# A change to a kernel

A Trainium2 kernel in raw Bass. Each change is traced through the code before it is run; then its result is given, and at the end why.

## The inputs

From the reference program:

~~~python
kernel_name = 'mk_adaln_ffn_d2_seqx_r4_0f5260'
~~~

The reference program's inputs, by name, type and shape:

~~~text
x: float32 [32, 64, 512]
cond_2048: float32 [32, 512]
L0_cond_coupling: float32 [512, 512]
L0_cond_bias: float32 [512]
L0_ffn_w1: float32 [2048, 512]
L0_ffn_w2: float32 [512, 2048]
L1_cond_W_emb: float32 [512, 1024]
L1_cond_b_emb: float32 [1024]
L1_cond_g_norm: float32 [512]
L1_cond_W_qkv: float32 [512, 1536]
L1_cond_g_q: float32 [32]
L1_cond_g_k: float32 [32]
L1_cond_W_out: float32 [512, 512]
L1_ffn_weight: bfloat16 [512, 512]
L1_ffn_bias: bfloat16 [512]
~~~

## The kernel

This version passes the check below. Parts that the changes do not touch are left out, as marked.

~~~python
import concourse.bass as bass
from concourse import mybir
from contextlib import ExitStack
def linear_terms(h, eps, beta, rates):
    def add(*terms):
        out = {}
        for k, d in terms:
            for name, v in d.items():
                out[name] = out.get(name, 0.0) + k * v
        return out
    q = [{"q": 1.0}] + [{f"z{s}": rates[s - 2]} for s in (2, 3, 4)]
    p = [{"p": 1.0}]
    for s in range(3):
        step = rates[s] * eps
        p.append(add((1.0, p[0]), (step, q[s]), (-step * beta, p[s])))
    p_next = add((-1 / 3, p[0]), (1 / 3, p[1]), (2 / 3, p[2]), (1 / 3, p[3]),
                 (rates[3] * eps, q[3]), (-rates[3] * eps * beta, p[3]))
    rest1 = add((-1.0, p[0]))
    rest2 = add((1 / rates[1], q[0]), (-1.0, p[1]))
    rest3 = add((1 / rates[2], q[0]), (-1.0, p[2]))
    rest4 = add((-1 / 3, q[0]), (1 / 3, q[1]), (2 / 3, q[2]), (-rates[3], p[3]))
    return rest1, rest2, rest3, rest4, p_next
def reservoir_ffn_attention_kernel(nc, x, cond, cond_T, coupling_T, bias, w1_T, w2_T, W_emb, b_emb, g_norm,
                                   W_qkv, g_q, g_k, W_out, wf_T, bf, out):
    f32, bf16, f8 = mybir.dt.float32, mybir.dt.bfloat16, mybir.dt.float8e4
    ALU, ACT, AX = mybir.AluOpType, mybir.ActivationFunctionType, mybir.AxisListType.X
    B, T, N = x.shape
    F = w1_T.shape[1]
    P = 128
    J = P // B
    NJ = N // J
    KC = N // P
    FC = F // P
    TS = P // B
    G = T // TS
    STAGES = 4
    SLOTS = TS * STAGES
    D = g_q.shape[0]
    HEADS = N // D
    HR = P // D
    PAIRS = B // 2
    H, EPSILON, ALPHA, BETA, CLAMP = 0.01, 0.08, 0.7, 0.8, 20.0
    SHIFT = ALPHA / BETA
    RATE = [H / 2, H / 2, H, H / 6]
    LIN1, LIN2, LIN3, LIN4, PNEXT = linear_terms(H, EPSILON, BETA, RATE)
    LIFT = [1 + 1 / RATE[0], 1.0, 1.0, 1 + 1 / (3 * RATE[3])]
    IN_SCALE = [1.0, RATE[0], RATE[1], RATE[2]]
    ROUND = 12582912.0
    ROOT_N, ROOT_F = float(N) ** 0.5, float(F) ** 0.5
    x1_dram = nc.dram_tensor("x1_dram", [B, T, N], f32, kind="Internal").ap()
    v_dram = nc.dram_tensor("v_dram", [B, T, N], f32, kind="Internal").ap()
    ctx = ExitStack()
    with ctx:
        def sb(name, shape, dt=f32):
            return ctx.enter_context(nc.sbuf_tensor(name, shape, dt))
        def sem(name):
            return ctx.enter_context(nc.semaphore(name))
        W_c = sb("W_c", [P, KC, N])
        big = sb("big", [P, 16384])
        QT = big[:, 0:8192].rearrange("p (c b t) -> p c b t", c=KC, b=B)
        KT = big[:, 8192:16384].rearrange("p (c b t) -> p c b t", c=KC, b=B)
# ... lines 62 to 66 left out
        oT = wo[:, :].rearrange("p (c t) -> p c t", c=KC)
        W_x = sb("W_x", [P, KC, 3 * N])
        W_o = W_c
# ... lines 70 to 73 left out
        ones = sb("ones", [P, P])
        round_c = sb("round_c", [P, 1])
        half, minus_half = sb("half", [P, 1]), sb("minus_half", [P, HEADS])
        bias_N = sb("bias_N", [P, NJ])
        drive_raw, drive = sb("drive_raw", [P, TS, NJ]), sb("drive", [P, TS, NJ])
        q_ring = sb("q_ring", [P, TS, NJ])
        q_raw, p_raw, p_st = sb("q_raw", [P, NJ]), sb("p_raw", [P, NJ]), sb("p_st", [P, NJ])
        z = [None, None] + [sb(f"z{s}", [P, NJ]) for s in (2, 3, 4)]
# ... lines 82 to 85 left out
        lin3a, lin4a, p_a = sb("lin3a", [P, NJ]), sb("lin4a", [P, NJ]), sb("p_a", [P, NJ])
        q_tok, x_tok = sb("q_tok", [P, N]), sb("x_tok", [P, N])
        junk_q, junk_h, junk_x = (sb(n, [P, N], bf16) for n in ("junk_q", "junk_h", "junk_x"))
        y_q = sb("y_q", [P, N])
        r1 = sb("r1", [P, N], bf16)
        r1T = sb("r1T", [P, KC, P], bf16)
        h = sb("h", [P, F])
        cond4 = h[:, N:2 * N]
        r2 = sb("r2", [P, F], bf16)
        hT = sb("hT", [P, FC, P], bf16)
        x1, x2 = sb("x1", [P, N]), sb("x2", [P, N])
        x2T = sb("x2T", [P, KC, P])
        qk_sq = sb("qk_sq", [P, 2, N])
        qk_n = sb("qk_n", [P, N])
        v_tok = sb("v_tok", [P, N])
        ada_scale, ada_shift = sb("ada_scale", [P, N]), sb("ada_shift", [P, N])
        gain_q, gain_k = sb("gain_q", [P, 1]), sb("gain_k", [P, 1])
        small = sb("small", [P, 256])
        ss_q, mx_q, norm_q = small[:, 0:1], small[:, 1:2], small[:, 2:3]
# ... lines 105 to 113 left out
        y_max, y_scale, out_scale = small[:, 50:51], small[:, 51:52], small[:, 52:53]
        y_maxes = small[:, 160:176]
# ... lines 116 to 118 left out
        PT = at_rest[:, 0:1024].rearrange("p (g t) -> p g t", t=P)
        qk_pair = [at_rest[:, 1024 * (1 + m):1024 * (2 + m)].rearrange("p (w c t) -> p w c t", w=2, c=KC) for m in range(2)]
        expo = [at_rest[:, 1024 * (3 + m):1024 * (4 + m)].rearrange("p (g k) -> p g k", k=T) for m in range(2)]
        v_pair = [at_rest[:, 5120 + 512 * m:5632 + 512 * m].rearrange("p (b c f) -> p b c f", b=2, c=2) for m in range(2)]
        o_n = qk_n
        y_q8 = h[:, :].bitcast(f8).rearrange("p (c t) -> p c t", c=KC)
        x1_in, y_out = [q_tok, x_tok], [v_tok, x2]
        y_b = [r2[:, 0:N], r2[:, N:2 * N]]
        row_max, row_recip = sb("row_max", [P, HEADS]), sb("row_recip", [P, 2, HEADS // 2])
        PS = ctx.enter_context(nc.psum_tensor("PS", [P, 8, 512], f32))
        ic = PS[:, 0, 0:NJ]
        ps_up = [PS[:, 1, :], PS[:, 2, :]]
        ps_down = PS[:, 2, :]
        ps_T3, ps_T4 = PS[:, 3, :], PS[:, 4, :]
        ps_T3b, ps_T4b = PS[:, 3, :].bitcast(bf16), PS[:, 4, :].bitcast(bf16)
        ps_qkv = [PS[:, 5, :], PS[:, 6, :], PS[:, 7, :]]
        names = """ld_coupling ld_state ld_bias ld_w1 ld_w2 ld_emb ld_cond ld_bemb ld_gnorm ld_wqkv ld_gains
# ... lines 136 to 142 left out
            h_sumsq h_absmax h_total h_norm h_scale h_rounded h_quant hT_ps hT_ready down_ready
            x1_ready x1_sumsq x1_var x1_rms x2_scaled x2_ready x2T_ps x2T_ready qkv_ready
            qk_squared qk_sumsq qk_var qk_rms qk_normed qkT_ps qkT_done v_ready
            pair_loaded0 pair_loaded1 logits_ready max_ready shifted exp_ready PT_ps PT_ready o_ps recip_ready
            o_ready oT_ps oT_done wout_ps y_done ymax_step ymax_ps y_factor yq_ready f_ps f_bf f_bias f_done
            x1_loaded0 x1_loaded1 stored0 stored1 passed""".split()
        S = {n: sem(n) for n in names}
        def at(n, level, per, c):
            return n * per + (c - level * per)
        def wait(eng, name, value):
            if isinstance(value, int) and value <= 0:
                return
            eng.wait_ge(S[name], value)
        def hold(eng, *pairs):
            for name, value in pairs:
                wait(eng, name, value)
            eng.sem_inc(S["passed"], 1)
        block = ctx.enter_context(nc.Block())
        def run_groups(eng, group):
            for n in range(3):
                group(n, n)
            with eng.Fori(3, G - 1) as i:
                group(i, 3)
            for n in range(G - 1, G + 3):
                group(n, n)
        def parts(kind):
            return kind < G, kind == G - 1, 1 <= kind <= G, 2 <= kind <= G + 1, 3 <= kind <= G + 2
        def step_of(n, t):
            return n * TS + t
        def slot_of(n, s):
            return n * SLOTS + s
        def load_pair(sp, a, m):
            for w, src in enumerate((QT, KT)):
                sp.dma_start(qk_pair[m][:, w, :, :].rearrange("p c (b t) -> p c b t", b=2),
                             src[:, :, bass.ds(a * 2, 2), :]).then_inc(S[f"pair_loaded{m}"], 16)
            for e in range(2):
                for b in range(2):
                    sp.dma_start(v_pair[m][T * e:T * e + T, b, :, :],
                                 v_dram[bass.ds(a * 2 + b, 1), :, :].rearrange(
                                     "o t (c e f) -> (o t) c e f", e=2, f=P)[:, :, e, :]
                                 ).then_inc(S[f"pair_loaded{m}"], 16)
        x1_rows = x1_dram.rearrange("(a b) t n -> a (b t) n", b=2)
        out_rows = out.rearrange("(a b) t n -> a (b t) n", b=2)
        @block.sync
        def _(sp):
# ... lines 188 to 213 left out
            def group(n, kind):
                rec, last, up, down, att = parts(kind)
                if rec and not last:
                    hold(sp, ("drive_ready", n + 1))
                    for j in range(J):
                        sp.dma_start(drive_raw[B * j:B * j + B, :, :],
                                     x[:, bass.ds(n * TS + TS, TS), NJ * j:NJ * j + NJ]).then_inc(S["drive_loaded"], 16)
                if down:
                    hold(sp, ("x1_ready", at(n, 2, 1, 0)))
                    for t in range(TS):
                        sp.dma_start(x_tok[B * t:B * t + B, :],
                                     x[:, bass.ds(n * TS + (t - 2 * TS), 1), :].rearrange("b t d -> (b t) d")
                                     ).then_inc(S["x_loaded"], 16)
                def gather(t):
                    hold(sp, ("q_clipped", step_of(n, t + 1)))
                    for j in range(J):
                        sp.dma_start(q_tok[B * t:B * t + B, NJ * j:NJ * j + NJ],
                                     q_ring[B * j:B * j + B, t, :]).then_inc(S["q_gathered"], 16)
                if att:
                    hold(sp, ("v_ready", at(n, 3, 1, 1)))
                    for t in range(TS):
                        sp.dma_start(v_dram[:, bass.ds(n * TS + (t - 3 * TS), 1), :].rearrange("b t d -> (b t) d"),
                                     v_tok[B * t:B * t + B, :]).then_inc(S["v_stored"], 16)
                if rec:
                    hold(sp, ("q_rounded", at(n, 1, 1, 1)), ("q_absmax", at(n, 1, 1, 1)))
                    gather(0)
                if down:
                    hold(sp, ("x1_ready", at(n, 2, 1, 1)))
                    for t in range(TS):
                        sp.dma_start(x1_dram[:, bass.ds(n * TS + (t - 2 * TS), 1), :].rearrange("b t d -> (b t) d"),
                                     x1[B * t:B * t + B, :]).then_inc(S["x1_stored"], 16)
                if rec:
                    for t in range(1, TS):
                        gather(t)
            run_groups(sp, group)
            wait(sp, "ic_ready", G * SLOTS)
            sp.dma_start(W_o[:, :, :], W_out.rearrange("(c p) n -> p c n", p=P)).then_inc(S["ld_wout"], 16)
            sp.wait_ge(S["qkT_done"], 2 * G)
            sp.wait_ge(S["v_stored"], 16 * TS * G)
            for m in range(2):
                load_pair(sp, m, m)
            with sp.Fori(0, PAIRS // 2 - 1) as i:
                for m in range(2):
                    hold(sp, ("o_ps", i * 2 + (m + 1)))
                    load_pair(sp, i * 2 + (m + 2), m)
            sp.wait_ge(S["x1_stored"], 16 * TS * G)
            def load_x1(a, m):
                sp.dma_start(x1_in[m][:, :], x1_rows[bass.ds(a, 1), :, :].rearrange("a p n -> (a p) n")
                             ).then_inc(S[f"x1_loaded{m}"], 16)
            def store_out(a, m):
                hold(sp, ("f_done", a + 1))
                sp.dma_start(out_rows[bass.ds(a, 1), :, :].rearrange("a p n -> (a p) n"),
                             y_out[m][:, :]).then_inc(S[f"stored{m}"], 16)
# ... lines 267 to 277 left out
        def _(pool):
            nc.gpsimd.memset(ident[:, :], 0.0).then_inc(S["consts_zero"], 1)
            nc.gpsimd.memset(ident_b[:, :], 0.0).then_inc(S["consts_zero"], 1)
            nc.gpsimd.memset(ones[:, :], 1.0).then_inc(S["consts_ready"], 1)
            nc.gpsimd.memset(half[:, :], 0.5).then_inc(S["consts_ready"], 1)
            nc.gpsimd.memset(minus_half[:, :], -0.5).then_inc(S["consts_ready"], 1)
            nc.gpsimd.memset(round_c[:, :], ROUND).then_inc(S["consts_ready"], 1)
            pool.wait_ge(S["consts_zero"], 2)
            for m in (ident, ident_b):
                nc.gpsimd.affine_select(out=m[:, :], in_=m[:, :], compare_op=ALU.not_equal, fill=1.0, base=0,
                                        pattern=[[-1, P]], channel_multiplier=1).then_inc(S["consts_ready"], 1)
            pool.wait_ge(S["ld_bias"], 16 * J)
            nc.gpsimd.tensor_scalar(bias_N[:, :], bias_N[:, :], -SHIFT, None, ALU.add).then_inc(S["bias_shifted"], 1)
            pool.wait_ge(S["bias_shifted"], 1)
            pool.wait_ge(S["consts_ready"], 6)
            def add_bias():
                nc.gpsimd.tensor_tensor(drive[:, :, :], drive_raw[:, :, :],
                                        bias_N[:, :].unsqueeze(1).broadcast_to([P, TS, NJ]),
                                        ALU.add).then_inc(S["drive_ready"], 1)
            pool.wait_ge(S["drive_loaded"], 16 * J)
            add_bias()
            OPS = 15
# ... lines 300 to 305 left out
                    def op(ins):
                        ins.then_inc(S["pool_rec"], 1)
                    def times(dst, src, k):
                        op(nc.gpsimd.tensor_scalar(dst[:, :], src, float(k), 0.0, ALU.mult, ALU.add))
                    def plus(dst, a, b):
                        return nc.gpsimd.tensor_tensor(dst[:, :], a[:, :], b[:, :], ALU.add)
# ... lines 312 to 372 left out
                        nc.gpsimd.tensor_tensor(rms_qk[:, hs], var_qk[:, hs], minus_half[:, :], ALU.pow
                                                ).then_inc(S["qk_rms"], 1)
            run_groups(pool, group)
        @block.scalar
        def _(act):
            act.wait_ge(S["qT_ready"], 1)
            nc.scalar.activation(tanhT[:, :], qT[:, :], ACT.Tanh).then_inc(S["tanh_ready"], 1)
# ... lines 380 to 392 left out
                def round_h(level, c):
                    wait(act, "h_scale", at(n, level, 6, 6))
                    hc = h[:, N * c:N * c + N]
                    nc.scalar.activation(hc, hc, ACT.Identity, scale=k_h[4], bias=round_c[:, :]
                                         ).then_inc(S["h_rounded"], 1)
                def gelu(c):
                    wait(act, "up_ready", at(n, 1, 4, c + 1))
                    wait(act, "h_quant", at(n, 1, 2, 0))
                    nc.scalar.activation(h[:, N * c:N * c + N], ps_up[c % 2], ACT.Gelu, scale=k_q[5]
                                         ).then_inc(S["gelu_done"], 1)
                def square_h(c):
                    wait(act, "gelu_done", at(n, 1, 4, c + 1))
                    wait(act, "h_sumsq", at(n, 1, 4, c))
                    wait(act, "h_total", at(n, 1, 2, 0))
                    nc.scalar.activation(junk_h[:, :], h[:, N * c:N * c + N], ACT.Square, accum_out=ss_h[:, c:c + 1]
                                         ).then_inc(S["h_sumsq"], 1)
# ... lines 409 to 455 left out
                                             scale=RATE[s % STAGES] if s % STAGES < 3 else 1.0
                                             ).then_inc(S["tanh_ready"], 1)
            run_groups(act, group)
            with act.Fori(0, PAIRS // 2) as i:
                for m in range(2):
                    a1 = i * 2 + (m + 1)
                    wait(act, "shifted", a1)
                    nc.scalar.activation(expo[m][:, :, :], expo[m][:, :, :], ACT.Exp).then_inc(S["exp_ready"], 1)
                    wait(act, "PT_ps", a1)
                    nc.scalar.activation(PT[:, 4:8, :], PS[:, 5, :].rearrange("p (g t) -> p g t", g=4), ACT.Copy
                                         ).then_inc(S["PT_ready"], 1)
                    wait(act, "oT_ps", a1)
                    nc.scalar.activation(oT[:, :, bass.ds((i * 2 + m) * P, P)],
                                         ps_T4.rearrange("p (c t) -> p c t", c=KC), ACT.Copy).then_inc(S["oT_done"], 1)
            act.wait_ge(S["y_factor"], 4)
            for c in (2, 3):
                nc.scalar.activation(y_q8[:, c, :], oT[:, c, :], ACT.Copy, scale=y_scale, saturate=False).then_inc(S["yq_ready"], 1)
            with act.Fori(0, PAIRS // 2) as i:
                for m in range(2):
                    wait(act, "f_ps", i * 2 + (m + 1))
                    wait(act, "f_bias", i * 2 + m)
                    nc.scalar.activation(y_b[m], PS[:, m, :], ACT.Copy, scale=out_scale).then_inc(S["f_bf"], 1)
        @block.vector
        def _(dve):
# ... lines 480 to 484 left out
            def drives(t):
                nc.vector.scalar_tensor_tensor(out=v1[:, :], in0=p_st[:, :], scalar=LIN1["p"], in1=drive[:, t, :],
                                               op0=ALU.mult, op1=ALU.add).then_inc(S["v1_ready"], 1)
                nc.vector.scalar_tensor_tensor(out=v2[:, :], in0=p_st[:, :], scalar=LIN2["p"], in1=drive[:, t, :],
                                               op0=ALU.mult, op1=ALU.add).then_inc(S["v2_ready"], 1)
# ... lines 490 to 527 left out
            def scales(name, k, mx, norm, root, mean, base):
                nc.vector.tensor_scalar(k[0], norm, 1e-12, 1.0 / root, ALU.max, ALU.mult).then_inc(S[name], 1)
                wait(dve, name, base + 1)
                nc.vector.reciprocal(k[1], k[0]).then_inc(S[name], 1)
                wait(dve, name, base + 2)
                nc.vector.tensor_scalar(k[2], mx, k[1], 1e-5, ALU.mult, ALU.max).then_inc(S[name], 1)
                wait(dve, name, base + 3)
                nc.vector.reciprocal(k[3], k[2]).then_inc(S[name], 1)
                nc.vector.tensor_scalar(k[5], k[2], 1.0 / 127, mean, ALU.mult, ALU.mult).then_inc(S[name], 1)
                wait(dve, name, base + 4)
                nc.vector.tensor_scalar(k[4], k[3], 127.0, k[1], ALU.mult, ALU.mult).then_inc(S[name], 1)
            def group(n, kind):
                rec, last, up, down, att = parts(kind)
                def clip_q(to, count):
                    nc.vector.tensor_scalar(q_ring[:, to, :], q_raw[:, :], CLAMP, -CLAMP, ALU.min, ALU.max
                                            ).then_inc(S["q_clipped"], 1)
                    wait(dve, "q_clipped", count)
# ... lines 545 to 603 left out
                def ternary_input(c):
                    wait(dve, "h_rounded", at(n, 2, 4, 2 * c + 2))
                    wait(dve, "hT_ps", at(n, 2, 2, 0))
                    cs = slice(F // 2 * c, F // 2 * (c + 1))
                    nc.vector.tensor_scalar(r2[:, cs], h[:, cs], -ROUND, None, ALU.add).then_inc(S["h_quant"], 1)
                def keep_hT(c):
                    wait(dve, "hT_ps", at(n, 2, 2, c + 1))
                    wait(dve, "down_ready", at(n, 2, 1, 0))
                    nc.vector.tensor_copy(hT[:, FC // 2 * c:FC // 2 * (c + 1), :],
                                          (ps_T3b, ps_T4b)[c].rearrange("p (c t) -> p c t", c=FC // 2)
                                          ).then_inc(S["hT_ready"], 1)
                def head_sums(w):
                    wait(dve, "qk_squared", at(n, 3, 2, w + 1))
                    wait(dve, "qk_var", at(n, 3, 2, 0))
                    nc.vector.tensor_reduce(ss_qk[:, HEADS * w:HEADS * w + HEADS],
                                            qk_sq[:, w, :].rearrange("p (h d) -> p h d", d=D), AX, ALU.add
                                            ).then_inc(S["qk_sumsq"], 1)
                def head_norm(w):
                    wait(dve, "qk_rms", at(n, 3, 2, w + 1))
                    wait(dve, "qkT_ps", at(n, 3, 2, w))
                    nc.vector.tensor_tensor(qk_n[:, :].rearrange("p (h d) -> p h d", d=D),
                                            ps_qkv[w].rearrange("p (h d) -> p h d", d=D),
                                            rms_qk[:, HEADS * w:HEADS * w + HEADS].unsqueeze(2).broadcast_to([P, HEADS, D]),
                                            ALU.mult).then_inc(S["qk_normed"], 1)
# ... lines 628 to 698 left out
            def soften(a1, m):
                logits = PS[:, 0:4, 0:256].rearrange("p r (c k) -> p r c k", k=T)
                wait(dve, "logits_ready", a1)
                nc.vector.tensor_reduce(row_max[:, :].rearrange("p (r c) -> p r c", c=KC), logits, AX, ALU.max
                                        ).then_inc(S["max_ready"], 1)
                wait(dve, "max_ready", a1)
                wait(dve, "PT_ps", a1 - 2)
                nc.vector.tensor_tensor(expo[m][:, :, :].rearrange("p (r c) k -> p r c k", c=KC), logits,
                                        row_max[:, :].rearrange("p (r c) -> p r c", c=KC).unsqueeze(3
                                            ).broadcast_to([P, HR, KC, T]), ALU.subtract).then_inc(S["shifted"], 1)
            def finish(i, m):
                a1 = i * 2 + (m + 1)
                wait(dve, "PT_ps", a1)
                wait(dve, "o_ps", i * 2 + m)
                nc.vector.tensor_copy(PT[:, 0:4, :], PS[:, 4, :].rearrange("p (g t) -> p g t", g=4)
                                      ).then_inc(S["PT_ready"], 1)
                wait(dve, "o_ps", a1)
                nc.vector.reciprocal(row_recip[:, :, :], PS[:, 6:8, 256:256 + 8]).then_inc(S["recip_ready"], 1)
                wait(dve, "recip_ready", a1)
                wait(dve, "oT_ps", i * 2 + m)
                for e in range(2):
                    nc.vector.tensor_tensor(
                        o_n[:, :].rearrange("p (c e r d) -> p c e r d", e=2, r=HR, d=D)[:, :, e, :, :],
                        PS[:, 6 + e, 0:256].rearrange("p (c r d) -> p c r d", r=HR, d=D),
                        row_recip[:, e, :].rearrange("p (c r) -> p c r", r=HR).unsqueeze(3).broadcast_to([P, 2, HR, D]),
                        ALU.mult).then_inc(S["o_ready"], 1)
            soften(1, 0)
            with dve.Fori(0, PAIRS // 2 - 1) as i:
                soften(i * 2 + 2, 1)
                finish(i, 0)
                soften(i * 2 + 3, 0)
                finish(i, 1)
            soften(PAIRS, 1)
            finish(PAIRS // 2 - 1, 0)
            finish(PAIRS // 2 - 1, 1)
            for k in range(4):
                for c in range(KC):
                    dve.wait_ge(S["wout_ps"], k * KC + KC)
                    blk = oT[:, c, 512 * k:512 * k + 512]
                    nc.vector.tensor_tensor(blk, PS[:, 4 * (k % 2) + c, :], blk, ALU.add).then_inc(S["y_done"], 1)
                    dve.wait_ge(S["y_done"], k * KC + c + 1)
                    nc.vector.tensor_reduce(y_maxes[:, k * KC + c:k * KC + c + 1], blk, AX, ALU.max,
                                            apply_absolute_value=True).then_inc(S["ymax_step"], 1)
            dve.wait_ge(S["ymax_step"], 16)
            nc.vector.tensor_reduce(y_max, y_maxes, AX, ALU.max).then_inc(S["ymax_step"], 1)
            dve.wait_ge(S["ymax_ps"], 1)
            nc.vector.tensor_reduce(top[:, 1:2], PS[0:1, 0, 0:P], AX, ALU.max).then_inc(S["ymax_step"], 1)
            dve.wait_ge(S["ymax_ps"], 2)
            nc.vector.tensor_scalar(y_max, PS[:, 1, 0:1], 1e-6, None, ALU.max).then_inc(S["y_factor"], 1)
            dve.wait_ge(S["y_factor"], 1)
            nc.vector.reciprocal(y_scale, y_max).then_inc(S["y_factor"], 1)
            nc.vector.tensor_scalar(out_scale, y_max, wf_max, None, ALU.mult).then_inc(S["y_factor"], 1)
            dve.wait_ge(S["y_factor"], 3)
            nc.vector.tensor_scalar(y_maxes, y_maxes, 1.0, None, ALU.mult).then_inc(S["y_factor"], 1)
            for c in (0, 1):
                nc.vector.tensor_scalar(y_q8[:, c, :], oT[:, c, :], y_scale, None, ALU.mult, saturate=False).then_inc(S["yq_ready"], 1)
            dve.wait_ge(S["ld_bf"], 16)
            with dve.Fori(0, PAIRS // 2) as i:
                for m in range(2):
# ... lines 758 to 765 left out
        def _(pe):
            def mm(o, a, b, start, stop):
                return nc.tensor.matmul(o, a, b, start=start, stop=stop)
# ... lines 769 to 787 left out
                def couple(s):
                    wait(pe, "tanh_ready", slot_of(n, s + 1))
                    for c in range(KC):
                        for j in range(J):
                            m = mm(ic[B * j:B * j + B, :], tanhT[:, B * c:B * c + B], W_c[:, c, NJ * j:NJ * j + NJ],
                                   c == 0, c == KC - 1)
                    m.then_inc(S["ic_ready"], 1)
                def transpose_h(k):
                    wait(pe, "h_quant", at(n, 2, 2, k + 1))
                    if k == 0:
                        wait(pe, "qkT_done", at(n, 4, 2, 2))
                    else:
                        wait(pe, "x2T_ready", at(n, 2, 1, 0))
                    for c in range(FC // 2):
                        f = FC // 2 * k + c
                        m = nc.tensor.transpose((ps_T3b, ps_T4b)[k][:, P * c:P * c + P], r2[:, P * f:P * f + P],
                                                ident_b[:, :])
                    m.then_inc(S["hT_ps"], 1)
                def down_part(k):
                    if k == 0:
                        wait(pe, "w_ready", 2)
                        wait(pe, "gelu_done", at(n, 2, 4, 4))
                        wait(pe, "hT_ready", at(n, 2, 2, 1))
                    if k == 2:
                        wait(pe, "hT_ready", at(n, 2, 2, 2))
                    for c in range(4 * k, 4 * k + 4):
                        m = mm(ps_down, hT[:, c, :], w2_q[:, c, :], c == 0, c == FC - 1)
                    if k == 3:
                        m.then_inc(S["down_ready"], 1)
                def up_part(c):
                    if c == 0:
                        wait(pe, "w_ready", 2)
                        wait(pe, "r1T_ready", at(n, 1, 1, 1))
                    wait(pe, "gelu_done", at(n, 1, 4, c - 1))
                    if c == 1 and down:
                        wait(pe, "x1_ready", at(n, 2, 1, 1))
                    for k in range(KC):
                        m = mm(ps_up[c % 2], r1T[:, k, :], w1_q[:, k, N * c:N * c + N], k == 0, k == KC - 1)
                    m.then_inc(S["up_ready"], 1)
                def project(level, k):
                    w, c = divmod(k, KC)
                    if c == 0:
                        wait(pe, "x2T_ready", at(n, level, 1, 1))
                        if w < 2:
                            wait(pe, "qk_normed", at(n, level, 2, w + 1 - 2))
                        else:
                            wait(pe, "v_ready", at(n, level, 1, 0))
                    m = mm(ps_qkv[w], x2T[:, c, :], W_x[:, c, N * w:N * w + N], c == 0, c == KC - 1)
                    if c == KC - 1:
                        m.then_inc(S["qkv_ready"], 1)
# ... lines 838 to 873 left out
                        project(2, 2 * (s - 12))
                        project(2, 2 * (s - 12) + 1)
            run_groups(pe, group)
            def logits(a, i, m):
                wait(pe, f"pair_loaded{m}", i * 96 + 96)
                wait(pe, "shifted", a)
                for c in range(KC):
                    for b in range(2):
                        for r in range(HR):
                            mmr = mm(PS[T * b:T * b + T, r, T * c:T * c + T],
                                     qk_pair[m][D * r:D * r + D, 0, c, T * b:T * b + T],
                                     qk_pair[m][D * r:D * r + D, 1, c, T * b:T * b + T], True, True)
                mmr.then_inc(S["logits_ready"], 1)
            def weighted(a, i, m):
                wait(pe, "exp_ready", a + 1)
                wait(pe, "oT_done", a)
                wait(pe, "PT_ready", a * 2)
                for r in range(HR):
                    for c in range(2):
                        g = 2 * r + c
                        t = nc.tensor.transpose(PS[:, 4 + g // 4, P * (g % 4):P * (g % 4) + P],
                                                expo[m][:, KC * r + 2 * c:KC * r + 2 * c + 2, :].rearrange("p a k -> p (a k)"),
                                                ident[:, :])
                t.then_inc(S["PT_ps"], 1)
                hold(pe, ("PT_ready", a * 2 + 2), ("o_ready", a * 2))
                for r in range(HR):
                    for c in range(2):
                        g = 2 * r + c
                        for e in range(2):
                            for b in range(2):
                                pr, pc = slice(T * e, T * e + T), slice(T * b, T * b + T)
                                mm(PS[pc, 6 + e, P * c + D * r:P * c + D * r + D], PT[pr, g, pc],
                                   v_pair[m][pr, b, c, D * r:D * r + D], True, True)
                                o = mm(PS[pc, 6 + e, 256 + HR * c + r:257 + HR * c + r], PT[pr, g, pc],
                                       ones[pr, 0:1], True, True)
                o.then_inc(S["o_ps"], 1)
                wait(pe, "o_ready", a * 2 + 2)
                for c in range(KC):
                    t = nc.tensor.transpose(ps_T4[:, P * c:P * c + P], o_n[:, P * c:P * c + P], ident[:, :])
                t.then_inc(S["oT_ps"], 1)
            logits(0, 0, 0)
            with pe.Fori(0, PAIRS // 2 - 1) as i:
                logits(i * 2 + 1, i, 1)
                weighted(i * 2, i, 0)
                logits(i * 2 + 2, i + 1, 0)
                weighted(i * 2 + 1, i, 1)
            logits(PAIRS - 1, PAIRS // 2 - 1, 1)
            weighted(PAIRS - 2, PAIRS // 2 - 1, 0)
            weighted(PAIRS - 1, PAIRS // 2 - 1, 1)
            pe.wait_ge(S["oT_done"], PAIRS)
            pe.wait_ge(S["ld_wout"], 16)
            for k in range(4):
                for c in range(KC):
                    if k >= 2:
                        pe.wait_ge(S["y_done"], (k - 2) * KC + c + 1)
                    for kk in range(KC):
                        m = mm(PS[:, 4 * (k % 2) + c, :], W_o[:, kk, P * c:P * c + P], oT[:, kk, 512 * k:512 * k + 512],
                               kk == 0, kk == KC - 1)
                    m.then_inc(S["wout_ps"], 1)
            pe.wait_ge(S["ymax_step"], 17)
            mm(PS[0:1, 0, 0:P], y_max, ident[:, :], True, True).then_inc(S["ymax_ps"], 1)
            pe.wait_ge(S["ymax_step"], 18)
            mm(PS[:, 1, 0:1], ones[0:1, :], top[:, 1:2], True, True).then_inc(S["ymax_ps"], 1)
            pe.wait_ge(S["yq_ready"], 4)
            pe.wait_ge(S["wf_step"], 5)
# ... lines 939 to 945 left out
def kernel(**inputs):
# ... lines 947 to 950 left out
    def laid(name):
        a = _np.asarray(inputs[name])
        return _np.ascontiguousarray(a)
    def turned(name):
        return _np.ascontiguousarray(_np.asarray(inputs[name]).T)
# ... lines 956 to 963 left out
    for name, a in given:
        arrays[f"in_{name}"] = a
        args.append(nc.dram_tensor(f"in_{name}", a.shape, _mybir.dt.from_np(a.dtype), kind="ExternalInput").ap())
    out = nc.dram_tensor("out_y", given[0][1].shape, _mybir.dt.float32, kind="ExternalOutput").ap()
# ... lines 968 to 971 left out
~~~

## The check

Each version is built for the chip and then run in the instruction-level simulator with its race detector on. The run must end, and the outputs must be finite and agree with the reference within bounds. A version can fail by a data race, a semaphore race, a deadlock, NaN or inf, wrong values, a read of memory that it has not written, or a refusal by the build. The simulator fills memory that was never written with NaN and refuses most reads of bytes that still belong to an earlier tile.

## Change 1, to the kernel above

~~~diff
--- before.py
+++ after.py
@@ -39,6 +39,7 @@
     HEADS = N // D
     HR = P // D
     PAIRS = B // 2
+    BLOCKS = PAIRS // 4
     H, EPSILON, ALPHA, BETA, CLAMP = 0.01, 0.08, 0.7, 0.8, 20.0
     SHIFT = ALPHA / BETA
     RATE = [H / 2, H / 2, H, H / 6]
@@ -75,7 +76,13 @@
         round_c = sb("round_c", [P, 1])
         half, minus_half = sb("half", [P, 1]), sb("minus_half", [P, HEADS])
         bias_N = sb("bias_N", [P, NJ])
-        drive_raw, drive = sb("drive_raw", [P, TS, NJ]), sb("drive", [P, TS, NJ])
+        arena = sb("arena", [P, 8192])
+        yT = arena[:, :].rearrange("p (c t) -> p c t", c=KC)
+        taken = [0]
+        def carve(words):
+            taken[0] += words
+            return arena[:, taken[0] - words:taken[0]]
+        drive_raw, drive = (carve(TS * NJ).rearrange("p (t n) -> p t n", t=TS) for _ in range(2))
         q_ring = sb("q_ring", [P, TS, NJ])
         q_raw, p_raw, p_st = sb("q_raw", [P, NJ]), sb("p_raw", [P, NJ]), sb("p_st", [P, NJ])
         z = [None, None] + [sb(f"z{s}", [P, NJ]) for s in (2, 3, 4)]
@@ -86,19 +93,19 @@
         lin3a, lin4a, p_a = sb("lin3a", [P, NJ]), sb("lin4a", [P, NJ]), sb("p_a", [P, NJ])
         q_tok, x_tok = sb("q_tok", [P, N]), sb("x_tok", [P, N])
         junk_q, junk_h, junk_x = (sb(n, [P, N], bf16) for n in ("junk_q", "junk_h", "junk_x"))
-        y_q = sb("y_q", [P, N])
+        y_q = carve(N)
         r1 = sb("r1", [P, N], bf16)
         r1T = sb("r1T", [P, KC, P], bf16)
-        h = sb("h", [P, F])
+        h = carve(F)
         cond4 = h[:, N:2 * N]
-        r2 = sb("r2", [P, F], bf16)
-        hT = sb("hT", [P, FC, P], bf16)
+        r2 = carve(F // 2).bitcast(bf16)
+        hT = carve(F // 2).bitcast(bf16).rearrange("p (c t) -> p c t", c=FC)
         x1, x2 = sb("x1", [P, N]), sb("x2", [P, N])
-        x2T = sb("x2T", [P, KC, P])
-        qk_sq = sb("qk_sq", [P, 2, N])
+        x2T = carve(N).rearrange("p (c t) -> p c t", c=KC)
+        qk_sq = carve(2 * N).rearrange("p (w n) -> p w n", w=2)
         qk_n = sb("qk_n", [P, N])
         v_tok = sb("v_tok", [P, N])
-        ada_scale, ada_shift = sb("ada_scale", [P, N]), sb("ada_shift", [P, N])
+        ada_scale, ada_shift = carve(N), carve(N)
         gain_q, gain_k = sb("gain_q", [P, 1]), sb("gain_k", [P, 1])
         small = sb("small", [P, 256])
         ss_q, mx_q, norm_q = small[:, 0:1], small[:, 1:2], small[:, 2:3]
@@ -121,9 +128,11 @@
         expo = [at_rest[:, 1024 * (3 + m):1024 * (4 + m)].rearrange("p (g k) -> p g k", k=T) for m in range(2)]
         v_pair = [at_rest[:, 5120 + 512 * m:5632 + 512 * m].rearrange("p (b c f) -> p b c f", b=2, c=2) for m in range(2)]
         o_n = qk_n
-        y_q8 = h[:, :].bitcast(f8).rearrange("p (c t) -> p c t", c=KC)
+        y_q8 = big[:, 0:2048].bitcast(f8).rearrange("p (c t) -> p c t", c=KC)
         x1_in, y_out = [q_tok, x_tok], [v_tok, x2]
-        y_b = [r2[:, 0:N], r2[:, N:2 * N]]
+        y_b = [big[:, 2048:2304].bitcast(bf16), big[:, 2304:2560].bitcast(bf16)]
+        VD = D + 1
+        v_ones = sb("v_ones", [P, 2, 2 * 2 * HR, VD])
         row_max, row_recip = sb("row_max", [P, HEADS]), sb("row_recip", [P, 2, HEADS // 2])
         PS = ctx.enter_context(nc.psum_tensor("PS", [P, 8, 512], f32))
         ic = PS[:, 0, 0:NJ]
@@ -143,7 +152,7 @@
             h_sumsq h_absmax h_total h_norm h_scale h_rounded h_quant hT_ps hT_ready down_ready
             x1_ready x1_sumsq x1_var x1_rms x2_scaled x2_ready x2T_ps x2T_ready qkv_ready
             qk_squared qk_sumsq qk_var qk_rms qk_normed qkT_ps qkT_done v_ready
-            pair_loaded0 pair_loaded1 logits_ready max_ready shifted exp_ready PT_ps PT_ready o_ps recip_ready
+            qk_loaded0 qk_loaded1 v_loaded0 v_loaded1 ones_ready v_ones_ready logits_ready max_ready shifted exp_ready PT_ps PT_ready o_ps recip_ready
             o_ready oT_ps oT_done wout_ps y_done ymax_step ymax_ps y_factor yq_ready f_ps f_bf f_bias f_done
             x1_loaded0 x1_loaded1 stored0 stored1 passed""".split()
         S = {n: sem(n) for n in names}
@@ -165,22 +174,28 @@
                 group(i, 3)
             for n in range(G - 1, G + 3):
                 group(n, n)
+        def run_pairs(eng, block_of_pairs):
+            block_of_pairs(0, 0)
+            with eng.Fori(1, BLOCKS - 1) as i:
+                block_of_pairs(i, 1)
+            block_of_pairs(BLOCKS - 1, BLOCKS - 1)
         def parts(kind):
             return kind < G, kind == G - 1, 1 <= kind <= G, 2 <= kind <= G + 1, 3 <= kind <= G + 2
         def step_of(n, t):
             return n * TS + t
         def slot_of(n, s):
             return n * SLOTS + s
-        def load_pair(sp, a, m):
+        def load_qk(sp, a, m):
             for w, src in enumerate((QT, KT)):
                 sp.dma_start(qk_pair[m][:, w, :, :].rearrange("p c (b t) -> p c b t", b=2),
-                             src[:, :, bass.ds(a * 2, 2), :]).then_inc(S[f"pair_loaded{m}"], 16)
+                             src[:, :, bass.ds(a * 2, 2), :]).then_inc(S[f"qk_loaded{m}"], 16)
+        def load_v(sp, a, m):
             for e in range(2):
                 for b in range(2):
                     sp.dma_start(v_pair[m][T * e:T * e + T, b, :, :],
                                  v_dram[bass.ds(a * 2 + b, 1), :, :].rearrange(
                                      "o t (c e f) -> (o t) c e f", e=2, f=P)[:, :, e, :]
-                                 ).then_inc(S[f"pair_loaded{m}"], 16)
+                                 ).then_inc(S[f"v_loaded{m}"], 16)
         x1_rows = x1_dram.rearrange("(a b) t n -> a (b t) n", b=2)
         out_rows = out.rearrange("(a b) t n -> a (b t) n", b=2)
         @block.sync
@@ -251,11 +266,14 @@
             sp.wait_ge(S["qkT_done"], 2 * G)
             sp.wait_ge(S["v_stored"], 16 * TS * G)
             for m in range(2):
-                load_pair(sp, m, m)
+                load_qk(sp, m, m)
+                load_v(sp, m, m)
             with sp.Fori(0, PAIRS // 2 - 1) as i:
                 for m in range(2):
-                    hold(sp, ("o_ps", i * 2 + (m + 1)))
-                    load_pair(sp, i * 2 + (m + 2), m)
+                    hold(sp, ("logits_ready", i * 2 + (m + 1)))
+                    load_qk(sp, i * 2 + (m + 2), m)
+                    hold(sp, ("v_ones_ready", i * 2 + (m + 1)))
+                    load_v(sp, i * 2 + (m + 2), m)
             sp.wait_ge(S["x1_stored"], 16 * TS * G)
             def load_x1(a, m):
                 sp.dma_start(x1_in[m][:, :], x1_rows[bass.ds(a, 1), :, :].rearrange("a p n -> (a p) n")
@@ -282,6 +300,7 @@
             nc.gpsimd.memset(half[:, :], 0.5).then_inc(S["consts_ready"], 1)
             nc.gpsimd.memset(minus_half[:, :], -0.5).then_inc(S["consts_ready"], 1)
             nc.gpsimd.memset(round_c[:, :], ROUND).then_inc(S["consts_ready"], 1)
+            nc.gpsimd.memset(v_ones[:, :, :, :], 1.0).then_inc(S["ones_ready"], 1)
             pool.wait_ge(S["consts_zero"], 2)
             for m in (ident, ident_b):
                 nc.gpsimd.affine_select(out=m[:, :], in_=m[:, :], compare_op=ALU.not_equal, fill=1.0, base=0,
@@ -373,6 +392,17 @@
                         nc.gpsimd.tensor_tensor(rms_qk[:, hs], var_qk[:, hs], minus_half[:, :], ALU.pow
                                                 ).then_inc(S["qk_rms"], 1)
             run_groups(pool, group)
+            pool.wait_ge(S["ones_ready"], 1)
+            def with_ones(i, m):
+                wait(pool, f"v_loaded{m}", i * 64 + 64)
+                nc.gpsimd.tensor_copy(v_ones[:, m, :, 0:D], v_pair[m].rearrange("p b c (r d) -> p (b c r) d", d=D)
+                                      ).then_inc(S["v_ones_ready"], 1)
+            for m in range(2):
+                with_ones(0, m)
+            with pool.Fori(1, PAIRS // 2) as i:
+                for m in range(2):
+                    hold(pool, ("o_ps", i * 2 + (m - 1)))
+                    with_ones(i, m)
         @block.scalar
         def _(act):
             act.wait_ge(S["qT_ready"], 1)
@@ -456,20 +486,26 @@
                                              scale=RATE[s % STAGES] if s % STAGES < 3 else 1.0
                                              ).then_inc(S["tanh_ready"], 1)
             run_groups(act, group)
-            with act.Fori(0, PAIRS // 2) as i:
-                for m in range(2):
-                    a1 = i * 2 + (m + 1)
-                    wait(act, "shifted", a1)
-                    nc.scalar.activation(expo[m][:, :, :], expo[m][:, :, :], ACT.Exp).then_inc(S["exp_ready"], 1)
-                    wait(act, "PT_ps", a1)
-                    nc.scalar.activation(PT[:, 4:8, :], PS[:, 5, :].rearrange("p (g t) -> p g t", g=4), ACT.Copy
+            def keep_oT(a):
+                wait(act, "oT_ps", a + 1)
+                nc.scalar.activation(oT[:, :, bass.ds(a * P, P)],
+                                     ps_T4.rearrange("p (c t) -> p c t", c=KC), ACT.Copy).then_inc(S["oT_done"], 1)
+            def pairs(i, kind):
+                for k in range(4):
+                    a, m = i * 4 + k, k % 2
+                    wait(act, "shifted", a + 1)
+                    nc.scalar.activation(expo[m], expo[m], ACT.Exp).then_inc(S["exp_ready"], 1)
+                    wait(act, "PT_ps", a + 1)
+                    wait(act, "o_ps", a)
+                    nc.scalar.activation(PT[:, 0:4, :], ps_T4.rearrange("p (g t) -> p g t", g=4), ACT.Copy
                                          ).then_inc(S["PT_ready"], 1)
-                    wait(act, "oT_ps", a1)
-                    nc.scalar.activation(oT[:, :, bass.ds((i * 2 + m) * P, P)],
-                                         ps_T4.rearrange("p (c t) -> p c t", c=KC), ACT.Copy).then_inc(S["oT_done"], 1)
+                    if not (kind == 0 and k == 0):
+                        keep_oT(i * 4 + (k - 1))
+            run_pairs(act, pairs)
+            keep_oT(PAIRS - 1)
             act.wait_ge(S["y_factor"], 4)
             for c in (2, 3):
-                nc.scalar.activation(y_q8[:, c, :], oT[:, c, :], ACT.Copy, scale=y_scale, saturate=False).then_inc(S["yq_ready"], 1)
+                nc.scalar.activation(y_q8[:, c, :], yT[:, c, :], ACT.Copy, scale=y_scale, saturate=False).then_inc(S["yq_ready"], 1)
             with act.Fori(0, PAIRS // 2) as i:
                 for m in range(2):
                     wait(act, "f_ps", i * 2 + (m + 1))
@@ -706,39 +742,43 @@
                 nc.vector.tensor_tensor(expo[m][:, :, :].rearrange("p (r c) k -> p r c k", c=KC), logits,
                                         row_max[:, :].rearrange("p (r c) -> p r c", c=KC).unsqueeze(3
                                             ).broadcast_to([P, HR, KC, T]), ALU.subtract).then_inc(S["shifted"], 1)
-            def finish(i, m):
-                a1 = i * 2 + (m + 1)
-                wait(dve, "PT_ps", a1)
-                wait(dve, "o_ps", i * 2 + m)
-                nc.vector.tensor_copy(PT[:, 0:4, :], PS[:, 4, :].rearrange("p (g t) -> p g t", g=4)
+            def finish(i, k, kind):
+                a = i * 4 + k
+                wait(dve, "PT_ps", a + 1)
+                wait(dve, "o_ps", a)
+                nc.vector.tensor_copy(PT[:, 4:8, :], PS[:, 5, :].rearrange("p (g t) -> p g t", g=4)
                                       ).then_inc(S["PT_ready"], 1)
-                wait(dve, "o_ps", a1)
-                nc.vector.reciprocal(row_recip[:, :, :], PS[:, 6:8, 256:256 + 8]).then_inc(S["recip_ready"], 1)
-                wait(dve, "recip_ready", a1)
-                wait(dve, "oT_ps", i * 2 + m)
+                if kind > 0:
+                    residual(i * 4 + (k - 4), i - 1, k)
+                wait(dve, "o_ps", a + 1)
+                nc.vector.reciprocal(row_recip[:, :, :].rearrange("p e (g o) -> p e g o", o=1),
+                                     PS[:, 6:8, 0:8 * VD].rearrange("p e (g d) -> p e g d", d=VD)[:, :, :, D:VD]
+                                     ).then_inc(S["recip_ready"], 1)
+                wait(dve, "recip_ready", a + 1)
+                wait(dve, "oT_ps", a)
                 for e in range(2):
                     nc.vector.tensor_tensor(
                         o_n[:, :].rearrange("p (c e r d) -> p c e r d", e=2, r=HR, d=D)[:, :, e, :, :],
-                        PS[:, 6 + e, 0:256].rearrange("p (c r d) -> p c r d", r=HR, d=D),
+                        PS[:, 6 + e, 0:8 * VD].rearrange("p (c r d) -> p c r d", r=HR, d=VD)[:, :, :, 0:D],
                         row_recip[:, e, :].rearrange("p (c r) -> p c r", r=HR).unsqueeze(3).broadcast_to([P, 2, HR, D]),
                         ALU.mult).then_inc(S["o_ready"], 1)
+            def residual(done, blk, c):
+                tokens = bass.ds(blk * 512, 512)
+                wait(dve, "wout_ps", done + 1)
+                nc.vector.tensor_tensor(yT[:, c, tokens], PS[:, 5, :], oT[:, c, tokens], ALU.add
+                                        ).then_inc(S["y_done"], 1)
+                wait(dve, "y_done", done + 1)
+                nc.vector.tensor_reduce(y_maxes[:, bass.ds(done, 1)], yT[:, c, tokens], AX, ALU.max,
+                                        apply_absolute_value=True).then_inc(S["ymax_step"], 1)
+            def pairs(i, kind):
+                for k in range(4):
+                    if not (kind == BLOCKS - 1 and k == 3):
+                        soften(i * 4 + (k + 2), (k + 1) % 2)
+                    finish(i, k, kind)
             soften(1, 0)
-            with dve.Fori(0, PAIRS // 2 - 1) as i:
-                soften(i * 2 + 2, 1)
-                finish(i, 0)
-                soften(i * 2 + 3, 0)
-                finish(i, 1)
-            soften(PAIRS, 1)
-            finish(PAIRS // 2 - 1, 0)
-            finish(PAIRS // 2 - 1, 1)
-            for k in range(4):
-                for c in range(KC):
-                    dve.wait_ge(S["wout_ps"], k * KC + KC)
-                    blk = oT[:, c, 512 * k:512 * k + 512]
-                    nc.vector.tensor_tensor(blk, PS[:, 4 * (k % 2) + c, :], blk, ALU.add).then_inc(S["y_done"], 1)
-                    dve.wait_ge(S["y_done"], k * KC + c + 1)
-                    nc.vector.tensor_reduce(y_maxes[:, k * KC + c:k * KC + c + 1], blk, AX, ALU.max,
-                                            apply_absolute_value=True).then_inc(S["ymax_step"], 1)
+            run_pairs(dve, pairs)
+            for c in range(KC):
+                residual(PAIRS - KC + c, BLOCKS - 1, c)
             dve.wait_ge(S["ymax_step"], 16)
             nc.vector.tensor_reduce(y_max, y_maxes, AX, ALU.max).then_inc(S["ymax_step"], 1)
             dve.wait_ge(S["ymax_ps"], 1)
@@ -751,7 +791,7 @@
             dve.wait_ge(S["y_factor"], 3)
             nc.vector.tensor_scalar(y_maxes, y_maxes, 1.0, None, ALU.mult).then_inc(S["y_factor"], 1)
             for c in (0, 1):
-                nc.vector.tensor_scalar(y_q8[:, c, :], oT[:, c, :], y_scale, None, ALU.mult, saturate=False).then_inc(S["yq_ready"], 1)
+                nc.vector.tensor_scalar(y_q8[:, c, :], yT[:, c, :], y_scale, None, ALU.mult, saturate=False).then_inc(S["yq_ready"], 1)
             dve.wait_ge(S["ld_bf"], 16)
             with dve.Fori(0, PAIRS // 2) as i:
                 for m in range(2):
@@ -874,8 +914,8 @@
                         project(2, 2 * (s - 12))
                         project(2, 2 * (s - 12) + 1)
             run_groups(pe, group)
-            def logits(a, i, m):
-                wait(pe, f"pair_loaded{m}", i * 96 + 96)
+            def logits(a, m, loads):
+                wait(pe, f"qk_loaded{m}", loads)
                 wait(pe, "shifted", a)
                 for c in range(KC):
                     for b in range(2):
@@ -884,10 +924,11 @@
                                      qk_pair[m][D * r:D * r + D, 0, c, T * b:T * b + T],
                                      qk_pair[m][D * r:D * r + D, 1, c, T * b:T * b + T], True, True)
                 mmr.then_inc(S["logits_ready"], 1)
-            def weighted(a, i, m):
+            def transposed_exponentials(a, m, residuals):
                 wait(pe, "exp_ready", a + 1)
-                wait(pe, "oT_done", a)
+                wait(pe, "oT_done", a - 1)
                 wait(pe, "PT_ready", a * 2)
+                wait(pe, "y_done", residuals)
                 for r in range(HR):
                     for c in range(2):
                         g = 2 * r + c
@@ -895,41 +936,49 @@
                                                 expo[m][:, KC * r + 2 * c:KC * r + 2 * c + 2, :].rearrange("p a k -> p (a k)"),
                                                 ident[:, :])
                 t.then_inc(S["PT_ps"], 1)
-                hold(pe, ("PT_ready", a * 2 + 2), ("o_ready", a * 2))
+            def weighted(a, m):
+                wait(pe, "v_ones_ready", a + 1)
+                hold(pe, ("o_ready", a * 2))
                 for r in range(HR):
                     for c in range(2):
                         g = 2 * r + c
                         for e in range(2):
                             for b in range(2):
                                 pr, pc = slice(T * e, T * e + T), slice(T * b, T * b + T)
-                                mm(PS[pc, 6 + e, P * c + D * r:P * c + D * r + D], PT[pr, g, pc],
-                                   v_pair[m][pr, b, c, D * r:D * r + D], True, True)
-                                o = mm(PS[pc, 6 + e, 256 + HR * c + r:257 + HR * c + r], PT[pr, g, pc],
-                                       ones[pr, 0:1], True, True)
+                                at_c = VD * (HR * c + r)
+                                o = mm(PS[pc, 6 + e, at_c:at_c + VD], PT[pr, g, pc],
+                                       v_ones[pr, m, 2 * HR * b + HR * c + r, :], True, True)
                 o.then_inc(S["o_ps"], 1)
+            def transposed_outputs(a):
                 wait(pe, "o_ready", a * 2 + 2)
                 for c in range(KC):
                     t = nc.tensor.transpose(ps_T4[:, P * c:P * c + P], o_n[:, P * c:P * c + P], ident[:, :])
                 t.then_inc(S["oT_ps"], 1)
-            logits(0, 0, 0)
-            with pe.Fori(0, PAIRS // 2 - 1) as i:
-                logits(i * 2 + 1, i, 1)
-                weighted(i * 2, i, 0)
-                logits(i * 2 + 2, i + 1, 0)
-                weighted(i * 2 + 1, i, 1)
-            logits(PAIRS - 1, PAIRS // 2 - 1, 1)
-            weighted(PAIRS - 2, PAIRS // 2 - 1, 0)
-            weighted(PAIRS - 1, PAIRS // 2 - 1, 1)
+            def out_projection(blk, c):
+                for k in range(KC):
+                    m = mm(PS[:, 5, :], W_o[:, k, P * c:P * c + P], oT[:, k, bass.ds(blk * 512, 512)], k == 0, k == KC - 1)
+                m.then_inc(S["wout_ps"], 1)
+            def pairs(i, kind):
+                for k in range(4):
+                    a, m = i * 4 + k, k % 2
+                    transposed_exponentials(a, m, i * 4 + (k - 4) if kind > 0 else 0)
+                    if not (kind == BLOCKS - 1 and k == 3):
+                        logits(a + 1, (k + 1) % 2, i * 64 + 32 * ((k + 1) // 2 + 1))
+                    wait(pe, "PT_ready", a * 2 + 2)
+                    if not (kind == 0 and k == 0):
+                        transposed_outputs(i * 4 + (k - 1))
+                    if kind > 0:
+                        wait(pe, "oT_done", i * 4)
+                        out_projection(i - 1, k)
+                    weighted(a, m)
+            logits(0, 0, 32)
+            pe.wait_ge(S["ld_wout"], 16)
+            run_pairs(pe, pairs)
+            transposed_outputs(PAIRS - 1)
             pe.wait_ge(S["oT_done"], PAIRS)
-            pe.wait_ge(S["ld_wout"], 16)
-            for k in range(4):
-                for c in range(KC):
-                    if k >= 2:
-                        pe.wait_ge(S["y_done"], (k - 2) * KC + c + 1)
-                    for kk in range(KC):
-                        m = mm(PS[:, 4 * (k % 2) + c, :], W_o[:, kk, P * c:P * c + P], oT[:, kk, 512 * k:512 * k + 512],
-                               kk == 0, kk == KC - 1)
-                    m.then_inc(S["wout_ps"], 1)
+            for c in range(KC):
+                pe.wait_ge(S["y_done"], PAIRS - KC + c)
+                out_projection(BLOCKS - 1, c)
             pe.wait_ge(S["ymax_step"], 17)
             mm(PS[0:1, 0, 0:P], y_max, ident[:, :], True, True).then_inc(S["ymax_ps"], 1)
             pe.wait_ge(S["ymax_step"], 18)
~~~

### Trace

1. Hunks in diff order.
- `BLOCKS = PAIRS // 4`.
- `arena` of 8192 words, with `yT` a view of all of it. `drive_raw`, `drive`, `y_q`, `h`, `r2`, `hT`, `x2T`, `qk_sq` and `ada_*` are carved from it.
- `y_q8` and `y_b` move to `big`; `v_ones` is new.
- `pair_loaded*` splits into `qk_loaded*` and `v_loaded*`; `ones_ready` and `v_ones_ready` are new.
- `run_pairs` is new; `load_pair` becomes `load_qk` and `load_v`, with new holds in sync.
- Pool memsets `v_ones` and copies V into it.
- Scalar takes PT 0:4 from bank 4 and delays `keep_oT` by one pair.
- Vector takes PT 4:8 from bank 5. `finish` reads banks 6-7 at stride 33, and `residual` reads bank 5 and writes `yT`.
- PE is split into `transposed_exponentials` (banks 4, 5), `logits` (0-3), `transposed_outputs` (4), `out_projection` (5) and `weighted` (6, 7).

2. Sizes. `big` gives KC*B*T = 8192, and `expo` gives 16 heads x T = 1024. So T = 64, B = 32, N = 512, KC = 4, F = 2048, PAIRS = 16, BLOCKS = 4, G = 16, D = 32, HR = 4. Carved words: 512+512+512+2048+1024+1024+512+1024+512+512 = 8192, exactly the arena. SBUF growth is the 4224 bytes of `v_ones`; hidden allocations prevent a full total, and nothing printed points to an overflow.

3. Does `yT` overwrite live carved data? The first `residual` waits `wout_ps`. That matmul follows PE's logits, which wait `qk_loaded`, and those loads were issued after sync's `wait_ge(S["qkT_done"], 2 * G)`. The last group's chain ends there. Parts of the group code are left out, so each reader cannot be listed; the printed readers, such as `head_sums` on `qk_sq`, feed that chain. No fault shows here.

4. `y_q8` occupies words 0:2048 of `big`: 8192 bytes for 4 x 2048 fp8. QT is last read by `load_qk` DMAs. PE waits their full counts before the last logits, and vector reaches `y_factor` only after later matmuls. `y_b` at 2048:2560 follows the same chain. Where the final weights lie is left out, so it is not judged.

5. New operands. `v_ones[pr, m, 8b+4c+r, :]` matches the copy order `(b c r)`. `at_c` runs to 33*7 = 231, ending at 264, inside the bank. Column 32 holds the ones, so its product is the row sum. The reciprocal reads `[P, 2, 8, 1]` into the same shape, and the head order 4c+r is the order in which `row_recip` is read. Row tiles e = 0 and 1 write separate banks 6 and 7. GpSimd touches only SBUF. All legal.

6. Load counts. Each `load_qk` adds 32. For pair a+1 the ordinal is 2i+(k+1)//2, so i*64 + 32*((k+1)//2+1) is right: i=0,k=0 gives 32 for m=1; k=1 gives 64 for m=0; i=3,k=2 gives 256 for m=1, the eighth load. `load_qk` of pair a+2 waits for pair a's logits. `load_v` adds 64 and waits for pair a's pool copy; `with_ones` waits i*64+64. It overwrites slot m after `o_ps` >= 2i+m-1, which means pair 2i+m-2 is finished. These orders hold.

7. Can the engines block each other? In PE trip a, the exponentials need pair a softened, which vector did in the previous trip. Logits(a+1) then feed `soften`; `finish` copies bank 5, scalar copies bank 4, and `PT_ready` reaches 2a+2. `transposed_outputs(a-1)` needs `o_ready` 2a from the earlier `finish`. At i=1,k=0, `oT_done` 4 is met by `keep_oT(3)`, which needs only `oT_ps` 4, already issued. `residual` then consumes bank 5 before vector waits `o_ps` a+1. No cycle.

8. Bank 5. `out_projection` follows `PT_ready` 2a+2, so vector's PT copy is finished. The next exponentials wait `y_done` a-4: at a=5 that is 1, residual 0, the right one. The tail waits `y_done` 12+c and is covered too.

9. Bank 4 in the middle. At a=6: the exponentials wait `oT_done` 5, meaning `keep_oT(4)` has read the bank. `transposed_outputs(5)` follows `PT_ready` 14, so scalar's PT copy has read the exponentials. The next writer, exponentials(7), waits `oT_done` 6, which covers `keep_oT(5)`. In the loop the protection of each outputs block is the wait `wait(pe, "oT_done", a - 1)` at the head of the following trip.

10. Bank 4 at the end. Trip 15 runs exponentials(15) with `oT_done` >= 14, then `transposed_outputs(14)` into `ps_T4`, `oT_done` >= 12, `out_projection(2, 3)`, and `weighted(15)`. After `run_pairs` comes `transposed_outputs(PAIRS - 1)`, which writes bank 4 again, and there is no exponentials(16) in between. Is `keep_oT(14)`, whose completion makes `oT_done` 15, ordered before that write? The block's own wait is `wait(pe, "o_ready", a * 2 + 2)` = 32.

11. Indirect paths to `oT_done` 15. `o_ready` 32 comes from vector's `finish(3, 3, ...)`, which waits `PT_ps` 16, `o_ps` 15, `wout_ps` 12, `y_done` 12, `o_ps` 16, `recip_ready` 16 and `oT_ps` 15. `oT_ps` is PE's own increment, showing that the outputs were written, not that scalar read them. `weighted(15)` waits `v_ones_ready` 16, from pool, which depends on `o_ps` 14, and `o_ready` 30. `PT_ready` 32 includes scalar's copy for pair 15, but that copy precedes `keep_oT(14)` in scalar's program. The wait `pe.wait_ge(S["oT_done"], PAIRS)` stands after `transposed_outputs(PAIRS - 1)`. The old code made every `weighted` wait `oT_done` a before its exponentials, with its outputs block after that; the new tail lost that cover. No path exists.

12. Consequence: scalar's read of `ps_T4` for pair 14 and PE's transposes for pair 15 touch the same bytes of bank 4 unordered. The Trainium skill's PSUM page says that a TensorE write and a ScalarE read of one bank and quadrant at once are a collision, neither arbitrated nor stalled. PE normally spends many matmuls between the two, so values would probably survive, but no semaphore guarantees it.

13. The rest of the tail: `o_n` is rewritten after `oT_ps` a, so it is covered. The maximum matmuls into banks 0 and 1 follow the last softening, and `y_maxes` has columns 0..15 filled before `ymax_step` 16. No other fault found.

14. Forecast: the bank 4 hazard between `keep_oT(14)` and `transposed_outputs(15)` is the sole fault found. It is absent from every loop trip and present in the epilogue on every run as a missing order, so the race detector should report a data race there.

Verdict before the run: it fails with a data race (chance of passing: 10 in 100).

### Result

The version failed with a data race.

~~~text
PsumBankConflict: PSUM bank conflict (core 0): PE WRITE(PS) and the earlier Activation READ(PS) both use PSUM bank 4, partitions 0-31, and nothing orders them: the earlier instruction is Activation instruction #626 and engine PE is only synchronized with Activation instructions through #625.
Prior Instruction I-2307 : ACT Activation wait:S[oT_ps]>=15 out=[dt.float32@wo_set+1792:[[8192, 128], [2048, 4], [1, 128]]] in=[dt.float32@PS_set+2048:[[4096, 128], [1, 512]], 0, 1, 0] func=ActivationFunctionType.Copy  update:S[oT_done]++1
Current Instruction I-7537 :  PE Matmult wait:S[o_ready]>=32 out=[dt.float32@PS_set+2048:[[4096, 128], [1, 128]]] in=[dt.float32@ident_set:[[128, 128], [1, 128]], dt.float32@qk_n_set:[[512, 128], [1, 128]]] start_tensor_calc=True stop_tensor_calc=True is_transpose=True tile_size=(128, 128) tile_position=(0, 0) 
~~~

## Trying a fix

Steps 10 and 11 found this. I-2307 is scalar's `keep_oT(14)`, waiting `oT_ps` 15 and reading bank 4; I-7537 is the first transpose of `transposed_outputs(PAIRS - 1)`, waiting only `o_ready` 32. The epilogue call needs `oT_done` 15, that is `PAIRS - 1`, before it; loop trips already get theirs.

~~~diff
--- before.py
+++ after.py
@@ -975,4 +975,5 @@
             pe.wait_ge(S["ld_wout"], 16)
             run_pairs(pe, pairs)
+            pe.wait_ge(S["oT_done"], PAIRS - 1)
             transposed_outputs(PAIRS - 1)
             pe.wait_ge(S["oT_done"], PAIRS)
~~~

`keep_oT(14)` raises `oT_done` to 15 and needs only `oT_ps` 15, which PE issued in its last trip, and scalar's pair 15 copy, whose `PT_ps` 16 and `o_ps` 15 precede it. The new wait therefore orders the read before the write and cannot block. Semaphore counts and space are unchanged. The remaining risk is a second fault that the first one hid, in the tail or in left-out lines that use `big`. Chance of passing: 85 in 100.

The patched version passed the check.

The run confirms that `pe.wait_ge(S["oT_done"], PAIRS - 1)` orders `keep_oT(14)` before the epilogue's transposes and brings no deadlock; the patched version was not run on a chip. It cures the fault without undoing any part of the change. The only overlap given up is the illegal one, of scalar's read with PE's write in bank 4. The second fault that the forecast allowed for did not appear, and no other printed place needs the wait.

## Why change 1 failed

The rule is in the Trainium skill's PSUM page: a TensorE write meeting a ScalarE read in one bank and quadrant is not arbitrated and can return wrong data, so a semaphore must order them. Before the change, `wait(pe, "oT_done", a)` stood before the exponentials, and hence before the outputs block too. A chip is exposed whenever PE's write starts before scalar's read has ended; how often was not run.

The trace in hindsight. Steps 10 and 11 decided it: `o_ready` 32, `v_ones_ready` 16 and `PT_ready` 32 each fail to imply `oT_done` 15. The order that steps 7 to 9 find in the loop for banks 4 and 5 holds, with two corrections. Step 7 says that `keep_oT(3)` needs only `oT_ps` 4, but it also follows scalar's copy for pair 4, which needs `PT_ps` 5 and `o_ps` 4; PE has issued both by then, so no cycle arises. The last sentence of step 9 names the wait that keeps an outputs block's results until scalar has read them; the block's own write is kept behind the earlier read by `wait(pe, "oT_done", a - 1)` at the head of its own trip, and that is the wait the epilogue call lacked. Recounted: 8192 arena words, 4224 bytes, loads 32, 64 and 256, end column 264, `wout_ps` 12, `o_ps` 14.

Step 3 rested partly on left-out group lines, and step 4 left the final weights unjudged. Step 12's remark that values "would probably survive" is a guess, not run. The patched version keeps the arena, the stride of 33 and the load counts, so within the simulator those doubts close.

To carry over. When a pipelined loop delays a block by one trip, check the call peeled off after the loop: list the waits that the next trip's opening would have supplied, and for each one that guards memory the peeled call touches, find that wait, or an order that implies it, before the access.
